# Transformer encoder and decoder layer with relative-position attention and feed-forward

A Trainium2 kernel in raw Bass, and a series of changes to it. Each change is traced through the code, then its result is given.

The kernel encodes a 77-token context, then runs a decoder layer: projections, causal self-attention, cross-attention, output projections and a feed-forward network. Each stage opens a scope of SBUF and PSUM tensors and semaphores in Core, gives each engine its own instruction stream in a block, and clears the semaphores when the block has ended. The run helper walks 512-token groups or head-pair steps with a Fori loop and an unrolled tail. Most products take operands split into high and low float32r parts; the tensor engine fills PSUM, the scalar and vector engines empty it, and the sync engine moves most data between DRAM and SBUF, much of it double-buffered. Hand-placed semaphore counts, computed from the Step index in the decoder stages, order the hand-overs.

## The inputs

The reference program's inputs, by name, type and shape:

~~~text
x: float32 [2, 2048, 512]
ctx_1024: float32 [2, 77, 512]
L0_xattn_enc_in_w: float32 [1536, 512]
L0_xattn_enc_in_b: float32 [1536]
L0_xattn_enc_out_w: float32 [512, 512]
L0_xattn_enc_out_b: float32 [512]
L0_xattn_enc_ff1_w: float32 [2048, 512]
L0_xattn_enc_ff1_b: float32 [2048]
L0_xattn_enc_ff2_w: float32 [512, 2048]
L0_xattn_enc_ff2_b: float32 [512]
L0_xattn_enc_n1_s: float32 [512]
L0_xattn_enc_n1_b: float32 [512]
L0_xattn_enc_n2_s: float32 [512]
L0_xattn_enc_n2_b: float32 [512]
L0_xattn_enc_rel: float32 [256, 16]
L0_xattn_dec_sa_in_w: float32 [1536, 512]
L0_xattn_dec_sa_in_b: float32 [1536]
L0_xattn_dec_sa_out_w: float32 [512, 512]
L0_xattn_dec_sa_out_b: float32 [512]
L0_xattn_dec_ca_in_w: float32 [1536, 512]
L0_xattn_dec_ca_in_b: float32 [1536]
L0_xattn_dec_ca_out_w: float32 [512, 512]
L0_xattn_dec_ca_out_b: float32 [512]
L0_xattn_dec_ff1_w: float32 [2048, 512]
L0_xattn_dec_ff1_b: float32 [2048]
L0_xattn_dec_ff2_w: float32 [512, 2048]
L0_xattn_dec_ff2_b: float32 [512]
L0_xattn_dec_n1_s: float32 [512]
L0_xattn_dec_n1_b: float32 [512]
L0_xattn_dec_n2_s: float32 [512]
L0_xattn_dec_n2_b: float32 [512]
L0_xattn_dec_n3_s: float32 [512]
L0_xattn_dec_n3_b: float32 [512]
L0_xattn_dec_rel_self: float32 [256, 16]
L0_xattn_dec_rel_cross: float32 [256, 16]
~~~

## The kernel

This version passes the check below. Parts that the changes do not touch are left out, as marked.

~~~python
from contextlib import ExitStack
import concourse.bass as bass
from concourse import mybir
F32 = mybir.dt.float32
F32R = mybir.dt.float32r
ALU = mybir.AluOpType
ACT = mybir.ActivationFunctionType
AX_X = mybir.AxisListType.X
P = 128
B, T, S, D, H, DFF = 2, 2048, 77, 512, 16, 2048
HD = D // H
KC = D // P
FC = DFF // P
TOK = B * T
GW = 512
NG = TOK // GW
GB = T // GW
TT = GW // P
HC = P // HD
NPAIR = H // 2
KB = T // P
SP = S + 1
VW = HD + 1
QK = 3 * HD + 1
SCALE = float(HD) ** -0.5
EPS = 1e-6
NEG = -1.0e30
GL = 384
SE = B * S
class Core:
    def __init__(self, nc):
        self.nc = nc
        self.scopes = []
    def __enter__(self):
        self.scopes.append((ExitStack(), ExitStack(), []))
        return self
    def __exit__(self, *e):
        memory, block, sems = self.scopes.pop()
        block.close()
        if sems:
            with self.nc.Block() as clearing:
                @clearing.sync
                def _(sp):
                    for sem in sems:
                        sp.sem_clear(sem)
        memory.close()
    def sb(self, name, shape, dt=F32):
        return self.scopes[-1][0].enter_context(self.nc.sbuf_tensor(name, shape, dt))
    def ps(self, name, shape):
        return self.scopes[-1][0].enter_context(self.nc.psum_tensor(name, shape, F32))
    def sem(self, name):
        self.scopes[-1][2].append(self.scopes[-1][0].enter_context(self.nc.semaphore(name)))
        return self.scopes[-1][2][-1]
    def sems(self, prefix, names):
        return {n: self.sem(f"{prefix}_{n}") for n in names.split()}
    def block(self):
        return self.scopes[-1][1].enter_context(self.nc.Block())
def raw(ap):
    return ap.bitcast(F32)
def product(pe, out, terms):
    n = 3 * len(terms)
    k = 0
    for (sh, sl), (mh, ml) in terms:
# ... lines 64 to 66 left out
    return last
def waits(engine, sem, value):
    if not (isinstance(value, int) and value <= 0):
        engine.wait_ge(sem, value)
def encoder(k, io, dr, ident, identr):
    nc = k.nc
    with k:
# ... lines 74 to 82 left out
        G = k.sb("rel_rows", [H, 5, GL])
# ... lines 84 to 110 left out
        BO = BQK + 2 * KC
        BF1 = BO + KC
        BF2 = BF1 + FC
        BCK = BF2 + KC
        UNITS = ([("mean", 0), ("var", 0)] + [("qk", m) for m in range(2 * KC)] + [("v", b) for b in range(B)]
                 + [("att", b) for b in range(B)] + [("o", m) for m in range(KC)] + [("mean", 1), ("var", 1)]
                 + [("ff1", m) for m in range(FC)] + [("ff2", m) for m in range(KC)]
                 + [("ck", m) for m in range(KC)] + [("cv", b) for b in range(B)])
        def emptied(kind, m):
            name = {"mean": "xc", "att": "otc", "o": "x1", "ff1": "hid", "ff2": "mem", "ck": "cl"}.get(kind, kind)
            return s[name], (KC if kind == "mean" else 1) * (m + 1)
        block = k.block()
        @block.sync
        def _(sp):
            sp.dma_start(xT[:], io["ctxT"]).then_inc(s["x"], 16)
            sp.dma_start(cols[:], io["enc_cols"]).then_inc(s["cols"], 16)
            sp.dma_start(G[:], io["rel_rows"]).then_inc(s["grow"], 16)
            sp.dma_start(wqkv[:], io["enc_wqkv"]).then_inc(s["wqkv"], 16)
# ... lines 129 to 133 left out
            sp.wait_ge(s["g"], 2)
            sp.dma_start(dr["rows"].ap(), G[:]).then_inc(s["gs"], 16)
            sp.wait_ge(s["gs"], 16)
            W = 5 * GL
            sp.dma_start(dr["en_B"].ap(), bass.AP(dr["rows"], 4 * GL + S - 1, [[W, H], [-1, S], [1, S]])).then_inc(s["gs"], 16)
            sp.wait_ge(s["gs"], 32)
            for j in range(HC):
# ... lines 141 to 158 left out
        def _(pool):
            pool.memset(ident[:], 0.0).then_inc(s["idz"], 1)
            pool.wait_ge(s["idz"], 1)
            pool.affine_select(out=ident[:], in_=ident[:], compare_op=ALU.not_equal, fill=1.0, base=0,
                               pattern=[[-1, P]], channel_multiplier=1).then_inc(s["id"], 1)
# ... lines 164 to 239 left out
        def _(act):
            def square_root(n):
                act.wait_ge(s["xc"], KC * (n + 1))
                act.activation(sq[:], xc[:], ACT.Square).then_inc(s["sq"], 1)
                act.wait_ge(s["var"], n + 1)
                act.activation(sd[:], sd[:], ACT.Sqrt).then_inc(s["sd"], 1)
            act.wait_ge(s["id"], 1)
            act.activation(identr[:], ident[:], ACT.Copy).then_inc(s["idr"], 1)
            square_root(0)
            for b in range(B):
                act.wait_ge(s["sub"], b + 1)
                act.activation(sc[:], sc[:], ACT.Exp).then_inc(s["ex"], 1)
            square_root(1)
        @block.vector
        def _(dve):
# ... lines 255 to 259 left out
            def ready(n):
                dve.wait_ge(s["mm"], n + 1)
            dve.wait_ge(s["gx0"], 2)
            for i, f in ((0, far_sa), (1, far_sa), (2, far_ca), (3, far_ca)):
# ... lines 264 to 268 left out
            for n, (kind, m) in enumerate(UNITS):
# ... lines 270 to 273 left out
                    for c in range(KC):
                        ins = dve.tensor_tensor(xc[:, c, :], x[:, c, :], out[:, 0:SE], ALU.subtract)
                        ins.then_inc(s["xc"], 1)
                elif kind == "var":
                    ready(n)
                    dve.tensor_scalar(sd[:], out[:, 0:SE], EPS, None, ALU.add).then_inc(s["var"], 1)
                    dve.wait_ge(s["sd"], m + 1)
                    dve.reciprocal(rs[:], sd[:]).then_inc(s["rs"], 1)
                    dve.wait_ge(s["rs"], m + 1)
                    sc0, bi0 = (N1S, N1B) if m == 0 else (N2S, N2B)
                    for c in range(KC):
                        dve.scalar_tensor_tensor(xc[:, c, :], xc[:, c, :], cols[:, sc0 + c:sc0 + c + 1], rs[:],
                                                 ALU.mult, ALU.mult).then_inc(s["hs"], 1)
# ... lines 287 to 346 left out
class SplitWeights:
# ... lines 348 to 351 left out
    def load(self, sp, n):
        if n >= 2:
            sp.wait_ge(self.s["lo"], n - 1)
        sp.dma_start(self.stage[:, n % 2, :], self.jobs[n][0]).then_inc(self.s[f"in{n % 2}"], 16)
    def split(self, eng, n):
        _, hi, lo = self.jobs[n]
        eng.wait_ge(self.s[f"in{n % 2}"], 16 * (n // 2 + 1))
        eng.tensor_copy(hi, self.stage[:, n % 2, :]).then_inc(self.s["hi"], 1)
        eng.wait_ge(self.s["hi"], n + 1)
        eng.tensor_tensor(lo, self.stage[:, n % 2, :], raw(hi), ALU.subtract).then_inc(self.s["lo"], 1)
class Norm:
    def __init__(self, k, name, sb_cols, ident):
# ... lines 364 to 367 left out
        self.rstd = k.sb(f"{name}_rstd", [P, TT])
        self.xn = k.sb(f"{name}_xn", [P, TT, D])
        self.xf = k.sb(f"{name}_xf", [P, 2, GW])
        self.hi = k.sb(f"{name}_hi", [P, 2, KC, GW], F32R)
        self.lo = k.sb(f"{name}_lo", [P, 2, KC, GW], F32R)
        self.tp = [k.ps(f"{name}_tp{i}", [P, GW]) for i in range(2)]
        self.s = k.sems(name, "stat counted aggr eps std rstd normed turned scaled hi low")
    def start(self, pe):
        pe.sem_inc(self.s["scaled"], 1)
        pe.sem_inc(self.s["low"], 1)
    def normalise(self, dve, g, x):
        s = self.s
        for i in range(TT):
            dve.bn_stats(self.stat6[:, i, :], x[:, i, :]).then_inc(s["stat"], 1)
        dve.wait_ge(s["stat"], TT * g + TT)
        dve.sem_inc(s["counted"], 1)
        for i in range(TT):
            dve.bn_aggr(self.mv[:, i, :], self.stat6[:, i, :]).then_inc(s["aggr"], 1)
        dve.wait_ge(s["aggr"], TT * g + TT)
        dve.tensor_scalar(self.std[:], self.mv[:, :, 1], EPS, None, ALU.add).then_inc(s["eps"], 1)
        dve.wait_ge(s["std"], g.n + 1)
        dve.reciprocal(self.rstd[:], self.std[:]).then_inc(s["rstd"], 1)
        dve.wait_ge(s["rstd"], g.n + 1)
        waits(dve, s["turned"], KC * g)
        for i in range(TT):
            dve.tensor_scalar(self.xn[:, i, :], x[:, i, :], self.mv[:, i, 0:1], self.rstd[:, i:i + 1],
                              ALU.subtract, ALU.mult).then_inc(s["normed"], 1)
    def root(self, act, g):
        act.wait_ge(self.s["eps"], g.n + 1)
        act.activation(self.std[:], self.std[:], ACT.Sqrt).then_inc(self.s["std"], 1)
    def transpose(self, pe, g):
        s = self.s
        pe.wait_ge(s["normed"], TT * g + TT)
        for c in range(KC):
            waits(pe, s["scaled"], KC * g + c)
            for i in range(TT):
                last = pe.transpose(self.tp[c % 2][:, i * P:(i + 1) * P], self.xn[:, i, c * P:(c + 1) * P], self.ident[:])
            last.then_inc(s["turned"], 1)
    def scale(self, act, g, par, used):
        s = self.s
        for c in range(KC):
            act.wait_ge(s["turned"], KC * g + c + 1)
            waits(act, s["low"], KC * g + c)
            act.activation(self.xf[:, c % 2, :], self.tp[c % 2][:], ACT.Identity, bias=self.cols[:, 1, c:c + 1],
                           scale=self.cols[:, 0, c:c + 1]).then_inc(s["scaled"], 1)
            act.wait_ge(s["scaled"], KC * g + c + 2)
            if c == 0:
                waits(act, *used)
            act.activation(self.hi[:, par, c, :], self.xf[:, c % 2, :], ACT.Copy).then_inc(s["hi"], 1)
# ... lines 417 to 426 left out
class Step:
    def __init__(self, t, i, unroll=2, nbuf=2):
        self.t, self.i, self.unroll, self.nbuf = t, i, unroll, nbuf
    def __add__(self, k):
# ... lines 431 to 439 left out
    @property
    def uses(self):
        return self.t * (self.unroll // self.nbuf) + self.i // self.nbuf
    def cols(self, width):
        start = self.t * (self.unroll * width) + self.i * width
        return slice(start, start + width) if isinstance(start, int) else bass.ds(start, width)
def run(engine, count, slot, unroll=2, nbuf=2):
    with engine.Fori(0, count // unroll - 1) as t:
        for i in range(unroll):
            slot(Step(t, i, unroll, nbuf), unroll)
    for i in range(unroll):
        slot(Step(count // unroll - 1, i, unroll, nbuf), unroll - 1 - i)
def decoder_qkv(k, io, dr, ident):
    nc = k.nc
    NM = 2 * KC + TT
    with k:
        wh = k.sb("qkv_wh", [P, KC, 3 * D], F32R)
        wl = k.sb("qkv_wl", [P, KC, 3 * D], F32R)
        W = SplitWeights(k, "qkv_w", [(io["sa_wqkv"][:, c], wh[:, c, :], wl[:, c, :]) for c in range(KC)], 3 * D)
# ... lines 459 to 461 left out
        x = k.sb("qkv_x", [P, 2, TT, D])
        qst = k.sb("qkv_qst", [P, 4, 2, GW], F32R)
        vst = k.sb("qkv_vst", [P, 2, NPAIR, TT, 2, VW])
        ring = [k.ps(f"qkv_ring{i}", [P, GW]) for i in range(4)]
        norm = Norm(k, "ln1", lncols, ident)
        s = k.sems("qkv", "cols x0 x1 mm hi ev one q0 q1 q2 q3 v0 v1")
        block = k.block()
        @block.sync
        def _(sp):
            def load_x(g):
                waits(sp, norm.s["normed"], TT * g - TT)
                sp.dma_start(x[:, g.par], io["x"][:, g.cols(TT), :]).then_inc(s[f"x{g.par}"], 16)
            load_x(Step(0, 0))
# ... lines 475 to 480 left out
            def slot(g, left):
                if left >= 2:
                    load_x(g + 2)
                for m in range(2 * KC):
                    sp.wait_ge(s["ev"], NM * g + m + 4)
                    c = m % KC
                    dst = dr["qk"][m // KC]
                    sp.dma_start(dst[:, c * P:(c + 1) * P, g.cols(GW)].rearrange("l p t -> p l t"),
                                 raw(qst[:, m % 4])).then_inc(s[f"q{m % 4}"], 16)
                sp.wait_ge(s["ev"], NM * g + NM + 3)
                sp.dma_start(dr["v"][:, :, g.cols(TT), :].rearrange("a p k e -> p a k e"),
                             vst[:, g.par].rearrange("p a k h e -> p a k (h e)")).then_inc(s[f"v{g.par}"], 16)
# ... lines 493 to 498 left out
        def _(pe):
            norm.start(pe)
            pe.sem_inc(s["ev"], 3)
            norm.transpose(pe, Step(0, 0))
            pe.wait_ge(W.s["lo"], KC)
            def slot(g, left):
                norm.wait_ready(pe, g)
                for m in range(NM):
                    if m == 4 and left:
                        norm.transpose(pe, g + 1)
                    waits(pe, s["ev"], NM * g + m)
                    if m < 2 * KC:
                        terms = [((wh[:, c, m * P:(m + 1) * P], wl[:, c, m * P:(m + 1) * P]), norm.pair(g.par, c))
                                 for c in range(KC)]
                    else:
                        t = slice((m - 2 * KC) * P, (m - 2 * KC + 1) * P)
                        terms = [(norm.pair(g.par, c, t), (wh[:, c, 2 * D:], wl[:, c, 2 * D:])) for c in range(KC)]
                    mm = product(pe, ring[m % 4][:], terms)
                    mm.then_inc(s["mm"], 1)
            run(pe, NG, slot)
        @block.scalar
        def _(act):
            act.wait_ge(s["cols"], 48)
            norm.root(act, Step(0, 0))
            norm.scale(act, Step(0, 0), 0, (s["mm"], 0))
            def slot(g, left):
                if left:
                    norm.root(act, g + 1)
                for m in range(2 * KC):
                    if m == 4 and left:
                        norm.scale(act, g + 1, 1 - g.par, (s["mm"], NM * g))
                    act.wait_ge(s["mm"], NM * g + m + 1)
                    waits(act, s[f"q{m % 4}"], 16 * (2 * g + m // 4))
                    act.activation(qst[:, m % 4, 0, :], ring[m % 4][:], ACT.Identity,
                                   bias=bcol[:, m:m + 1]).then_inc(s["hi"], 1)
            run(act, NG, slot)
        @block.vector
        def _(dve):
            dve.memset(vst[:, :, :, :, :, HD:VW].rearrange("p a b c d e -> p (a b c d e)"), 1.0).then_inc(s["one"], 1)
            dve.wait_ge(s["x0"], 16)
            norm.normalise(dve, Step(0, 0), x[:, 0])
            for n in range(KC):
                W.split(dve, n)
            norm.low(dve, Step(0, 0), 0)
            dve.wait_ge(s["cols"], 48)
            dve.wait_ge(s["one"], 1)
            def slot(g, left):
                if left:
                    dve.wait_ge(s[f"x{1 - g.par}"], 16 * (g + 1).uses + 16)
                    norm.normalise(dve, g + 1, x[:, 1 - g.par])
                for m in range(NM):
                    if m == 4 and left:
                        norm.low(dve, g + 1, 1 - g.par)
                    out = ring[m % 4]
                    if m < 2 * KC:
                        dve.wait_ge(s["hi"], 2 * KC * g + m + 1)
                        dve.scalar_tensor_tensor(qst[:, m % 4, 1, :], out[:], bcol[:, m:m + 1],
                                                 raw(qst[:, m % 4, 0, :]), ALU.add, ALU.subtract).then_inc(s["ev"], 1)
                    else:
                        i = m - 2 * KC
                        dve.wait_ge(s["mm"], NM * g + m + 1)
                        if i == 0:
                            waits(dve, s[f"v{g.par}"], 16 * g.uses)
                        dve.tensor_tensor(vst[:, g.par, :, i, :, 0:HD], out[:].rearrange("p (a h d) -> p a h d", a=NPAIR, h=2),
                                          bvrow[:].rearrange("p (a h d) -> p a h d", a=NPAIR, h=2), ALU.add)\
                           .then_inc(s["ev"], 1)
            run(dve, NG, slot)
def units_of(causal):
    out = []
    for g in range(GB):
# ... lines 569 to 574 left out
                c0, bias = 0, (2 * P, 0) if g == 0 else (0, 0)
            out.append((g, kb, c0, *bias))
    return out
def max_steps_of(causal):
    out = []
    if causal:
        for h in range(2):
            for qb in range(KB):
                end, chunk = (qb + 1) * P, 0
                while end > 0:
                    k0 = max(0, end - 512)
                    w = end - k0
                    near = min(w, 2 * P)
                    bias = (w - near, 2 * P - near, near) if chunk == 0 else None
# ... lines 589 to 596 left out
def attention(k, name, dr, ident, identr, causal, weights):
    nc = k.nc
    N = NPAIR * B
    nbuf, ahead = (2, 1) if causal else (4, 2)
    unroll = nbuf
    KR = P if causal else S
    NK = T if causal else SP
    NKB = KB if causal else 1
    units, msteps = units_of(causal), max_steps_of(causal)
    NU, NM = len(units), len(msteps)
    NCH = max(r[3] for _, r in msteps) + 1
    near = [u for u in range(NU) if units[u][3]]
    NB = len(near)
    ends = {max(u for u in range(NU) if units[u][0] == g): g for g in range(GB)}
    first, per = (10, 3) if causal else (0, 2)
    turn_at = NU - 2 if causal else 1
    row_after = GB - 2 if causal else 0
    steps_at = {u: range(per * (u - first), min(NM, per * (u - first + 1))) for u in range(first, NU)
                if per * (u - first) < NM}
    inits = 5 + nbuf * (1 if causal else 3)
    assert sum(len(r) for r in steps_at.values()) == NM
    with k:
        qs = [k.sb(f"{name}_q{i}", [QK, 2, T], F32R) for i in range(nbuf)]
        ks = [k.sb(f"{name}_k{i}", [QK, 2, NK], F32R) for i in range(nbuf)]
        vs = [k.sb(f"{name}_v{i}", [KR, NKB, 2, VW]) for i in range(nbuf)]
        tb = [k.sb(f"{name}_tb{i}", [KR, 2, 2 * P]) for i in range(nbuf)]
        ub = [k.sb(f"{name}_ub{i}", [P, 2, 2 * P] if causal else [P, 2, 2, SP], F32R) for i in range(nbuf)]
        pr = k.sb(f"{name}_pr", [KR, 2, 2, GW])
        part = k.sb(f"{name}_part", [P, 2, KB, NCH])
        rmax = k.sb(f"{name}_rmax", [P, 2 * KB])
        neg = k.sb(f"{name}_neg", [2 * KB, P], F32R)
        osb = k.sb(f"{name}_osb", [P, 2, GW])
        st = [k.ps(f"{name}_st{i}", [P, 2, GW]) for i in range(2)]
        mp = [k.ps(f"{name}_mp{i}", [P, 512]) for i in range(2)]
        ov = [k.ps(f"{name}_ov{i}", [P, GW]) for i in range(2)]
        s = k.sems(name, "init in0 in1 in2 in3 scores bias exp av out st0 st1 chunk red max turned neg row")
        block = k.block()
        def place(n):
            return Step(n.t, n.i // B, n.unroll // B), n.i % B
        @block.sync
        def _(sp):
            def load(n):
                pair, b = place(n)
                waits(sp, s["av"], NU * n - (nbuf - 1) * NU + 1)
                to, done = n.par, s[f"in{n.par}"]
                q, kk = dr["qk"][0], dr["qk"][1] if causal else dr["ck"].ap()[b]
                tok = slice(b * T, (b + 1) * T)
                nk = T if causal else S
                kt = tok if causal else slice(0, S)
                rows = pair.cols(2 * HD)
                for part_, hl in enumerate((0, 0, 1)):
                    sp.dma_start(raw(qs[to][part_ * HD:(part_ + 1) * HD]),
                                 q[hl, rows, tok].rearrange("(h d) t -> d h t", d=HD)).then_inc(done, 16)
                for part_, hl in enumerate((0, 1, 0)):
                    sp.dma_start(raw(ks[to][part_ * HD:(part_ + 1) * HD, :, 0:nk]),
                                 kk[hl, rows, kt].rearrange("(h d) t -> d h t", d=HD)).then_inc(done, 16)
                heads = pair.cols(2)
                if causal:
                    sp.dma_start(vs[to][:].rearrange("p k h e -> p k (h e)"),
                                 dr["v"][pair.cols(1), :, b * KB:(b + 1) * KB, :].rearrange("a p k e -> (a p) k e"))\
                      .then_inc(done, 16)
                    sp.dma_start(tb[to][:], dr["sa_T"].ap()[heads].rearrange("h p j -> p h j")).then_inc(done, 16)
                    sp.dma_start(raw(ub[to][:]), dr["sa_U"].ap()[heads].rearrange("h p j -> p h j")).then_inc(done, 16)
                else:
                    sp.dma_start(vs[to][:].rearrange("p k h e -> p k (h e)"),
                                 dr["cv"].ap()[pair.cols(1), b:b + 1].rearrange("a k p e -> (a p) k e")).then_inc(done, 16)
                    sp.dma_start(tb[to][:], dr["ca_T"].ap()[heads].rearrange("h p j -> p h j")).then_inc(done, 16)
                    for i in range(2):
                        sp.dma_start(raw(ub[to][:, i, :, 0:S]), dr["ca_U"].ap()[heads][i].rearrange("(a p) j -> p a j", p=P))\
                          .then_inc(done, 16)
            def store(n, g):
                pair, b = place(n)
                sp.wait_ge(s["out"], GB * n + g + 2)
                for h in range(2):
                    sp.dma_start(dr["o"][pair.cols(2)][h, :, b * T + g * GW:b * T + (g + 1) * GW],
                                 osb[64 * h:64 * h + VW, g % 2, :]).then_inc(s[f"st{g % 2}"], 16)
            for n in range(nbuf - 1):
                load(Step(0, n, unroll, nbuf))
            def row(n):
                sp.wait_ge(s["neg"], n.n + 1)
                sp.dma_start(raw(qs[n.par][3 * HD:QK]), raw(neg[:])).then_inc(s["row"], 16)
            row(Step(0, 0, unroll, nbuf))
            def slot(n, left):
                if left >= nbuf - 1:
                    load(n + (nbuf - 1))
                for g in range(GB):
                    store(n, g)
                    if g == row_after and left:
                        row(n + 1)
            run(sp, N, slot, unroll, nbuf)
            for i in range(2):
                sp.wait_ge(s[f"st{i}"], 16 * N * GB)
        loads = 9 if causal else 10
        def landed(eng, n):
            eng.wait_ge(s[f"in{n.par}"], 16 * loads * n.uses + 16 * loads)
        @block.gpsimd
        def _(pool):
            if weights:
                for n in range(len(weights.jobs)):
                    weights.load(pool, n)
                    if n >= 1:
                        weights.split(pool, n - 1)
                weights.split(pool, len(weights.jobs) - 1)
        @block.tensor
        def _(pe):
            for name_ in ("exp", "av", "out", "red"):
                pe.sem_inc(s[name_], 1)
            def max_step(n, a):
                if a == 0:
                    landed(pe, n)
                    waits(pe, s["neg"], n.n if causal else 0)
                mms, _ = msteps[a]
                waits(pe, s["red"], NM * n + a)
                out = mp[a % 2]
                for c0, h, qb, k0, w, bias in mms:
                    last = pe.matmul(out[:, c0:c0 + w], qs[n.par][0:3 * HD, h, qb * P:(qb + 1) * P],
                                     ks[n.par][0:3 * HD, h, k0:k0 + w], start=True, stop=bias is None)
                    if bias:
                        b0, u0, bw = bias
                        rhs = ub[n.par][:, h, u0:u0 + bw] if causal else ub[n.par][:, h, u0, :]
                        last = pe.matmul(out[:, b0:b0 + bw], identr[:], rhs, start=False, stop=True)
                last.then_inc(s["chunk"], 1)
            def turn(n, between):
                pe.wait_ge(s["max"], n.n + 1)
                if between:
                    pe.wait_ge(s["red"], NM * n + NM + 2)
                pe.transpose(mp[0][0:2 * KB, 0:P], rmax[:], ident[:]).then_inc(s["turned"], 1)
                if not causal:
                    pe.wait_ge(s["neg"], n.n + 1)
            def scores(n, u):
                g, kb, c0, _, _ = units[u]
                if u == 0:
                    pe.wait_ge(s["row"], 16 * n + 16)
                waits(pe, s["exp"], NU * n + u)
                w = GW - c0
                for h in range(2):
                    last = pe.matmul(st[u % 2][0:KR, h, 0:w], ks[n.par][:, h, kb * P:kb * P + KR],
                                     qs[n.par][:, h, g * GW + c0:(g + 1) * GW], start=True, stop=True)
                last.then_inc(s["scores"], 1)
            def values(n, u):
                g, kb, c0, _, _ = units[u]
                if kb == 0:
                    waits(pe, s["out"], GB * n + g)
                pe.wait_ge(s["exp"], NU * n + u + 2)
                stop = u in ends
                for h in range(2):
                    last = pe.matmul(ov[g % 2][64 * h:64 * h + VW, c0:GW], vs[n.par][:, kb, h, :],
                                     pr[:, u % 2, h, 0:GW - c0], start=(kb == 0), stop=stop)
                last.then_inc(s["av"], 1)
            pe.wait_ge(s["init"], inits)
            for n in range(ahead):
                for a in range(NM):
                    max_step(Step(0, n, unroll, nbuf), a)
                if n == 0:
                    turn(Step(0, 0, unroll, nbuf), False)
            scores(Step(0, 0, unroll, nbuf), 0)
            def slot(n, left):
                for u in range(NU):
                    if u + 1 < NU:
                        scores(n, u + 1)
                    elif left:
                        scores(n + 1, 0)
                    if u == turn_at and left:
                        turn(n + 1, not causal and left >= ahead)
                    if left >= ahead:
                        for a in steps_at.get(u, ()):
                            max_step(n + ahead, a)
                    values(n, u)
            run(pe, N, slot, unroll, nbuf)
        @block.scalar
        def _(act):
            def slot(n, left):
                for u in range(NU):
                    w = GW - units[u][2]
                    if u in near:
                        act.wait_ge(s["bias"], NB * n + near.index(u) + 1)
                    else:
                        act.wait_ge(s["scores"], NU * n + u + 1)
                    waits(act, s["av"], NU * n + u)
                    act.activation(pr[:, u % 2, :, 0:w], st[u % 2][0:KR, :, 0:w], ACT.Exp,
                                   scale=SCALE).then_inc(s["exp"], 1)
            run(act, N, slot, unroll, nbuf)
        @block.vector
        def _(dve):
            for t in ks:
                dve.memset(raw(t[3 * HD:QK]), 1.0).then_inc(s["init"], 1)
            dve.memset(part[:], NEG).then_inc(s["init"], 1)
            if not causal:
                for t, u_ in zip(ks, ub):
                    dve.memset(raw(t[0:3 * HD, :, S:SP]), 0.0).then_inc(s["init"], 1)
                    dve.memset(raw(u_[:, :, :, S:SP]), 0.0).then_inc(s["init"], 1)
            for t in ov:
                dve.memset(t[:], 0.0).then_inc(s["init"], 1)
            for t in mp:
                dve.memset(t[:], 0.0).then_inc(s["init"], 1)
            dve.wait_ge(s["init"], inits)
            def reduce(n, a):
                _, (w, h, qb, chunk) = msteps[a]
                dve.wait_ge(s["chunk"], NM * n + a + 1)
                if a == 0:
                    waits(dve, s["max"], n.n)
                if causal:
                    dve.tensor_reduce(part[:, h, qb, chunk:chunk + 1], mp[a % 2][:, 0:w], AX_X, ALU.max)\
                       .then_inc(s["red"], 1)
                else:
                    dve.tensor_reduce(part[:, :, qb:qb + 2, 0], mp[a % 2][:].rearrange("p (h i k) -> p h i k", h=2, i=2)[:, :, :, 0:w],
                                      AX_X, ALU.max).then_inc(s["red"], 1)
                if a == NM - 1:
                    dve.wait_ge(s["red"], NM * n + NM + 1)
                    waits(dve, s["turned"], n.n)
                    dve.tensor_reduce(rmax[:], part[:].rearrange("p h b c -> p (h b) c"), AX_X, ALU.max)\
                       .then_inc(s["max"], 1)
            def negate(n):
                dve.wait_ge(s["turned"], n.n + 1)
                waits(dve, s["row"], 16 * n)
                dve.tensor_scalar(neg[:], mp[0][0:2 * KB, 0:P], -1.0, None, ALU.mult).then_inc(s["neg"], 1)
            def bias(n, u):
                _, _, _, w, t0 = units[u]
                if w:
# ... lines 816 to 818 left out
            def empty(n, u):
                if u in ends:
                    g = ends[u]
                    dve.wait_ge(s["av"], NU * n + u + 2)
                    waits(dve, s[f"st{g % 2}"], (32 * GB // 2) * n + 32 * (g // 2))
                    dve.tensor_copy(osb[:, g % 2, :], ov[g % 2][:]).then_inc(s["out"], 1)
            for n in range(ahead):
                for a in range(NM):
# ... lines 827 to 830 left out
            def slot(n, left):
                for u in range(NU):
                    if u + 1 < NU:
                        bias(n, u + 1)
                    elif left:
                        bias(n + 1, 0)
                    if u == turn_at and left:
                        negate(n + 1)
                    if u:
                        empty(n, u - 1)
                    if left >= ahead:
                        for a in steps_at.get(u, ()):
                            reduce(n + ahead, a)
                empty(n, NU - 1)
            run(dve, N, slot, unroll, nbuf)
def attention_out(k, name, io, dr, ident, w, src, dst, wq):
    nc = k.nc
    wo_h, wo_l = w
    with k:
        ot = k.sb(f"{name}o_ot", [P, 2, KC, GW])
# ... lines 851 to 859 left out
        if wq:
            lncols = k.sb(f"{name}o_lncols", [P, 2, KC])
            bcol = k.sb(f"{name}o_bcol", [P, KC])
            qst = k.sb(f"{name}o_qst", [P, 2, 2, GW], F32R)
            qps = [k.ps(f"{name}_qps{i}", [P, GW]) for i in range(2)]
            norm = Norm(k, f"{name}_ln", lncols, ident)
            sq = k.sems(f"{name}q", "mm hi ev held q0 q1")
        block = k.block()
        ncol = 48 if wq else 16
        @block.sync
        def _(sp):
            E = T * B // P * H
            for h in range(H):
                sp.dma_start(sums[h * P // H:(h + 1) * P // H],
                             dr["o"][h, HD].rearrange("(e t) -> e t", t=E)).then_inc(s["sums"], 16)
            sp.dma_start(brow[:], io[f"{name}_bo"].partition_broadcast(P)).then_inc(s["cols"], 16)
            if wq:
                sp.dma_start(lncols[:], io["ln2"]).then_inc(s["cols"], 16)
                sp.dma_start(bcol[:], io["ca_bq"]).then_inc(s["cols"], 16)
            sp.wait_ge(s["inv"], 1)
            sp.dma_start(dr["inv"].ap().rearrange("h (e t) -> (h e) t", t=E), inv[:]).then_inc(s["invst"], 16)
            sp.wait_ge(s["invst"], 16)
            def load_o(g):
                waits(sp, s["lo"], KC * g - KC)
# ... lines 884 to 897 left out
            def store_y(g):
                sp.wait_ge(s["y"], TT * g + TT)
                sp.dma_start(dst[:, g.cols(TT), :], y[:, g.par]).then_inc(s[f"st{g.par}"], 16)
            store_y(Step(0, 0))
            def slot(g, left):
                if left >= 2:
                    load_o(g + 2)
                if left >= 1:
                    store_y(g + 1)
                if left >= 2:
                    load_y(g + 2)
                if wq:
                    for m in range(KC):
                        sp.wait_ge(sq["ev"], KC * g + m + 2)
                        sp.sem_inc(sq["held"], 1)
                        sp.dma_start(dr["qk"][0][:, m * P:(m + 1) * P, g.cols(GW)].rearrange("l p t -> p l t"),
                                     raw(qst[:, m % 2])).then_inc(sq[f"q{m % 2}"], 16)
            run(sp, NG, slot)
            for i in range(2):
                sp.wait_ge(s[f"st{i}"], 16 * NG // 2)
                if wq:
                    sp.wait_ge(sq[f"q{i}"], 16 * NG * KC // 2)
        @block.gpsimd
        def _(pool):
            pool.wait_ge(s["cols"], ncol)
            def slot(g, left):
                pool.wait_ge(s[f"y{g.par}"], 16 * g.uses + 16)
                for i in range(TT):
                    pool.tensor_tensor(y[:, g.par, i, :], y[:, g.par, i, :], brow[:], ALU.add).then_inc(s["biased"], 1)
            run(pool, NG, slot)
# ... lines 928 to 943 left out
            def slot(g, left):
                if left:
                    project(g + 1)
                if wq:
                    norm.wait_ready(pe, g)
                    for m in range(KC):
                        waits(pe, sq["ev"], KC * g + m)
                        cols = slice(m * P, (m + 1) * P)
                        product(pe, qps[m % 2][:], [((wq[0][:, c, cols], wq[1][:, c, cols]), norm.pair(g.par, c))
                                                    for c in range(KC)]).then_inc(sq["mm"], 1)
                    if left:
                        norm.transpose(pe, g + 1)
# ... lines 956 to 970 left out
            def slot(g, left):
                if wq and left:
                    norm.root(act, g + 1)
                if wq:
                    for m in range(KC):
                        act.wait_ge(sq["mm"], KC * g + m + 1)
                        waits(act, sq[f"q{m % 2}"], 32 * g + 16 * (m // 2))
                        act.activation(qst[:, m % 2, 0, :], qps[m % 2][:], ACT.Identity,
                                       bias=bcol[:, m:m + 1]).then_inc(sq["hi"], 1)
                if left >= 2:
                    high(g + 2)
                if wq and left:
                    norm.scale(act, g + 1, 1 - g.par, (sq["mm"], KC * g))
# ... lines 984 to 1011 left out
            def slot(g, left):
                if left:
                    residual(g + 1)
                if wq:
                    for m in range(KC):
                        dve.wait_ge(sq["hi"], KC * g + m + 1)
                        dve.scalar_tensor_tensor(qst[:, m % 2, 1, :], qps[m % 2][:], bcol[:, m:m + 1],
                                                 raw(qst[:, m % 2, 0, :]), ALU.add, ALU.subtract).then_inc(sq["ev"], 1)
                if left >= 2:
                    divide(g + 2)
                if wq and left:
                    norm.low(dve, g + 1, 1 - g.par)
            run(dve, NG, slot)
def feed_forward(k, io, dr, ident, w1, w2, W2, src):
    nc = k.nc
    with k:
# ... lines 1028 to 1032 left out
        hh = k.sb("ff_hh", [P, 2, GW], F32R)
        hl = k.sb("ff_hl", [P, 2, GW], F32R)
        fps = [k.ps(f"ff_f{i}", [P, GW]) for i in range(2)]
        ops = [k.ps(f"ff_o{i}", [P, D]) for i in range(4)]
        norm = Norm(k, "ff_ln", lncols, ident)
        s = k.sems("ff", "cols y0 y1 mm relu hi lo used biased y st0 st1")
        block = k.block()
        @block.sync
        def _(sp):
            def load_y(g):
                waits(sp, s[f"st{g.par}"], 16 * g.uses)
                sp.dma_start(y[:, g.par], src[:, g.cols(TT), :]).then_inc(s[f"y{g.par}"], 16)
            load_y(Step(0, 0))
            sp.dma_start(lncols[:], io["ln3"]).then_inc(s["cols"], 16)
            sp.dma_start(b1[:], io["ff_b1"]).then_inc(s["cols"], 16)
            sp.dma_start(b2[:], io["ff_b2"].partition_broadcast(P)).then_inc(s["cols"], 16)
            def slot(g, left):
                if left:
                    load_y(g + 1)
                sp.wait_ge(s["y"], TT * g + TT)
                sp.dma_start(io["out"][:, g.cols(TT), :], y[:, g.par]).then_inc(s[f"st{g.par}"], 16)
            run(sp, NG, slot)
            for i in range(2):
                sp.wait_ge(s[f"st{i}"], 16 * NG // 2)
        @block.gpsimd
        def _(pool):
            for n in range(len(W2.jobs)):
                W2.load(pool, n)
                if n:
                    W2.split(pool, n - 1)
            W2.split(pool, len(W2.jobs) - 1)
            pool.wait_ge(s["cols"], 48)
            def slot(g, left):
                pool.wait_ge(norm.s["normed"], TT * g + TT)
                for i in range(TT):
                    pool.tensor_tensor(y[:, g.par, i, :], y[:, g.par, i, :], b2[:], ALU.add).then_inc(s["biased"], 1)
            run(pool, NG, slot)
        @block.tensor
        def _(pe):
# ... lines 1072 to 1093 left out
            def slot(g, left):
                for f in range(FC):
                    if f + 1 < FC:
                        first(g, f + 1)
                    elif left:
                        first(g + 1, 0)
                    if f == 4 and left:
                        norm.transpose(pe, g + 1)
                    if g.i == 0 and not isinstance(g.t, int):
                        pe.wait_ge(W2.s["lo"], 2 * f + 2)
                    second(g, f)
            run(pe, NG, slot)
        @block.scalar
        def _(act):
            act.wait_ge(s["cols"], 48)
            norm.root(act, Step(0, 0))
            norm.scale(act, Step(0, 0), 0, (s["mm"], 0))
            def slot(g, left):
                for f in range(FC):
                    if f == 1 and left:
                        norm.root(act, g + 1)
                    if f == 5 and left:
                        norm.scale(act, g + 1, 1 - g.par, (s["mm"], FC * g))
                    act.wait_ge(s["mm"], FC * g + f + 1)
                    waits(act, s["lo"], FC * g + f)
                    act.activation(hf[:, f % 2, :], fps[f % 2][:], ACT.Relu, bias=b1[:, f:f + 1]).then_inc(s["relu"], 1)
                    act.wait_ge(s["relu"], FC * g + f + 2)
                    waits(act, s["used"], FC * g + f)
                    act.activation(hh[:, f % 2, :], hf[:, f % 2, :], ACT.Copy).then_inc(s["hi"], 1)
            run(act, NG, slot)
        @block.vector
        def _(dve):
            dve.wait_ge(s["cols"], 48)
            dve.wait_ge(s["y0"], 16)
            norm.normalise(dve, Step(0, 0), y[:, 0])
            norm.low(dve, Step(0, 0), 0)
            def slot(g, left):
                for f in range(FC):
                    if f == 1 and left:
                        dve.wait_ge(s[f"y{1 - g.par}"], 16 * (g + 1).uses + 16)
                        norm.normalise(dve, g + 1, y[:, 1 - g.par])
                    if f == 5 and left:
                        norm.low(dve, g + 1, 1 - g.par)
                    dve.wait_ge(s["hi"], FC * g + f + 1)
                    dve.tensor_tensor(hl[:, f % 2, :], hf[:, f % 2, :], raw(hh[:, f % 2, :]), ALU.subtract)\
                       .then_inc(s["lo"], 1)
                dve.wait_ge(s["used"], FC * g + FC + 1)
                for i in range(TT):
                    dve.wait_ge(s["biased"], TT * g + i + 1)
                    dve.tensor_tensor(y[:, g.par, i, :], ops[i][:], y[:, g.par, i, :], ALU.add).then_inc(s["y"], 1)
            run(dve, NG, slot)
def transformer(nc, io):
    k = Core(nc)
    scratch = lambda name, shape: nc.dram_tensor(f"scratch_{name}", shape, F32, kind="Internal")
# ... lines 1148 to 1187 left out
def kernel(**inputs):
# ... lines 1189 to 1238 left out
    io = {n: nc.dram_tensor(f"in_{n}", v.shape, mybir.dt.from_np(v.dtype), kind="ExternalInput").ap()
          for n, v in arrays.items()}
    io["out"] = nc.dram_tensor("out_y", (P, NG * TT, D), F32, kind="ExternalOutput").ap()
# ... lines 1242 to 1245 left out
~~~

## The check

Each version is built for the chip and then run in the instruction-level simulator with its race detector on. The run must end, and the outputs must be finite and agree with the reference within bounds. A version can fail by a data race (a PSUM bank conflict among them), a semaphore race, a deadlock, NaN or inf, wrong values, a read of memory that it has not written, or a refusal by the build. The simulator fills memory that was never written with NaN and refuses most reads of bytes that still belong to an earlier tile.

## Change 1, to the kernel above

~~~diff
--- before.py
+++ after.py
@@ -444,7 +444,9 @@
         start = self.t * (self.unroll * width) + self.i * width
         return slice(start, start + width) if isinstance(start, int) else bass.ds(start, width)
 def run(engine, count, slot, unroll=2, nbuf=2):
-    with engine.Fori(0, count // unroll - 1) as t:
+    for i in range(unroll):
+        slot(Step(0, i, unroll, nbuf), unroll)
+    with engine.Fori(1, count // unroll - 1) as t:
         for i in range(unroll):
             slot(Step(t, i, unroll, nbuf), unroll)
     for i in range(unroll):
@@ -1099,7 +1101,7 @@
                         first(g + 1, 0)
                     if f == 4 and left:
                         norm.transpose(pe, g + 1)
-                    if g.i == 0 and not isinstance(g.t, int):
+                    if isinstance(g.n, int) and g.n == 0:
                         pe.wait_ge(W2.s["lo"], 2 * f + 2)
                     second(g, f)
             run(pe, NG, slot)
~~~

The change peels the first trip of run out of the Fori, which now starts at 1, and makes feed_forward wait on W2.s["lo"] only in group 0. Two things are to be checked: whether the group 0 waits on W2.s["lo"] cover every later second(g, f), and whether each slot still runs once per step, in order, with correct counts when Step carries the integer 0.

In group 0 the tensor engine meets `pe.wait_ge(W2.s["lo"], 2 * f + 2)` directly before `second(g, f)`, for f = 0 to 15, so the last wait asks for 32. `split` raises `lo` once per job, after waiting for that job's `hi`, and the count falls only at `sem_clear` in `__exit__`. For groups 1 to 7, `second(g, f)` stands behind the group 0 wait for the same f in the one tensor stream. A count that cannot fall needs no second wait.

`count // unroll` is 4 for NG = 8, 8 for the 16 causal steps and 4 for the 16 cross steps. The tail issues t = `count // unroll - 1`, so the Fori bound is excluded. The order is now t = 0, then 1 to 2 (1 to 6 for causal), then 3 (7): each step once, with `left` still `unroll` outside the tail.

With t = 0, `cols` returns a slice starting at `i * width`, `uses` is `i // nbuf`, and `waits` skips only values at or below 0, which any semaphore satisfies.

Verdict: it passes the check.

Result: the version passed the check.

## Change 2, to the kernel above

~~~diff
--- before.py
+++ after.py
@@ -1109,9 +1109,9 @@
             norm.root(act, Step(0, 0))
             norm.scale(act, Step(0, 0), 0, (s["mm"], 0))
             def slot(g, left):
+                if left:
+                    norm.root(act, g + 1)
                 for f in range(FC):
-                    if f == 1 and left:
-                        norm.root(act, g + 1)
                     if f == 5 and left:
                         norm.scale(act, g + 1, 1 - g.par, (s["mm"], FC * g))
                     act.wait_ge(s["mm"], FC * g + f + 1)
~~~

The change moves the scalar engine's norm.root(act, g + 1) in feed_forward from f == 1 to before the loop over f. Two things are to be checked: whether the vector engine can raise norm.s["eps"] for group g + 1 before the scalar engine has raised s["hi"] for f == 0 of group g, and whether norm.std is free for the in-place square root at that point.

In group 0 the vector engine has run `norm.normalise(dve, Step(0, 0), y[:, 0])`, so `norm.s["eps"]` is 1. Its `normalise` for group 1 stands at `f == 1`, behind `dve.wait_ge(s["hi"], FC * g + f + 1)` of f = 0, which asks for 1. The scalar engine raises `s["hi"]` with the Copy into `hh`, inside the loop over f. It now reaches `norm.root(act, g + 1)` first, and `root` waits for `eps` at 2.

The circle is closed: the scalar engine waits for `eps` 2 from the vector engine, and the vector engine waits for `hi` 1 from the scalar engine. No subtraction of the vector engine raises `s["lo"]`. `normed` stays at 4, so the gpsimd wait `TT * g + TT` for group 1, which is 8, never passes either.

`std` itself is free there. `normalise` waits for `rstd` after each `reciprocal`, so the next `eps` comes after the old `std` was read. The square root would be safe, but its wait is never met and the kernel deadlocks.

Verdict: it deadlocks.

Result: the version deadlocked.

~~~text
DeadlockException: Deadlock detected!
simulate(): machine quiescent with 46 timeline(s) still parked — deadlock:
  core 0 I-11613: parked on SemWait { wait: SyncWait { sync_type: semaphore, id: 124, ant_name: Some("ff_ln_normed"), wait_mode: sem_ge_reg, wait_value: None, wait_reg: Some("Pool_tmp_11610") }, receive_overhead_ns: 35 }
  core 0 I-11614: parked on DeviceAcquire { device: Engine { engine: Pool, component: WAIT_STAGE }, role: OTHER, parts: DeviceParts { mask: 65535, mode: 0 } }
  core 0 I-11615: parked on DeviceAcquire { device: Engine { engine: Pool, component: WAIT_STAGE }, role: OTHER, parts: DeviceParts { mask: 65535, mode: 0 } }
  core 0 I-11616: parked on DeviceAcquire { device: Engine { engine: Pool, component: WAIT_STAGE }, role: OTHER, parts: DeviceParts { mask: 65535, mode: 0 } }
[cut]
~~~

## Change 3, on top of change 1

~~~diff
--- before.py
+++ after.py
@@ -623,7 +623,7 @@
         vs = [k.sb(f"{name}_v{i}", [KR, NKB, 2, VW]) for i in range(nbuf)]
         tb = [k.sb(f"{name}_tb{i}", [KR, 2, 2 * P]) for i in range(nbuf)]
         ub = [k.sb(f"{name}_ub{i}", [P, 2, 2 * P] if causal else [P, 2, 2, SP], F32R) for i in range(nbuf)]
-        pr = k.sb(f"{name}_pr", [KR, 2, 2, GW])
+        pr = k.sb(f"{name}_pr", [KR, 4, 2, GW])
         part = k.sb(f"{name}_part", [P, 2, KB, NCH])
         rmax = k.sb(f"{name}_rmax", [P, 2 * KB])
         neg = k.sb(f"{name}_neg", [2 * KB, P], F32R)
@@ -633,6 +633,12 @@
         ov = [k.ps(f"{name}_ov{i}", [P, GW]) for i in range(2)]
         s = k.sems(name, "init in0 in1 in2 in3 scores bias exp av out st0 st1 chunk red max turned neg row")
         block = k.block()
+        end = Step(N // unroll - 1, unroll - 1, unroll, nbuf)
+        def before(n, u, lag, what):
+            if u >= lag:
+                what(n, u - lag)
+            elif not (isinstance(n.n, int) and n.n == 0):
+                what(n + (-1), NU + u - lag)
         def place(n):
             return Step(n.t, n.i // B, n.unroll // B), n.i % B
         @block.sync
@@ -763,10 +769,17 @@
                     if left >= ahead:
                         for a in steps_at.get(u, ()):
                             max_step(n + ahead, a)
-                    values(n, u)
+                    before(n, u, 1, values)
             run(pe, N, slot, unroll, nbuf)
+            values(end, NU - 1)
         @block.scalar
         def _(act):
+            def empty(n, u):
+                if u in ends:
+                    g = ends[u]
+                    act.wait_ge(s["av"], NU * n + u + 2)
+                    waits(act, s[f"st{g % 2}"], (32 * GB // 2) * n + 32 * (g // 2))
+                    act.activation(osb[:, g % 2, :], ov[g % 2][:], ACT.Copy).then_inc(s["out"], 1)
             def slot(n, left):
                 for u in range(NU):
                     w = GW - units[u][2]
@@ -774,10 +787,13 @@
                         act.wait_ge(s["bias"], NB * n + near.index(u) + 1)
                     else:
                         act.wait_ge(s["scores"], NU * n + u + 1)
-                    waits(act, s["av"], NU * n + u)
-                    act.activation(pr[:, u % 2, :, 0:w], st[u % 2][0:KR, :, 0:w], ACT.Exp,
+                    waits(act, s["av"], NU * n + u - 2)
+                    act.activation(pr[:, u % 4, :, 0:w], st[u % 2][0:KR, :, 0:w], ACT.Exp,
                                    scale=SCALE).then_inc(s["exp"], 1)
+                    before(n, u, 2, empty)
             run(act, N, slot, unroll, nbuf)
+            empty(end, NU - 2)
+            empty(end, NU - 1)
         @block.vector
         def _(dve):
             for t in ks:
@@ -843,7 +859,6 @@
                     if left >= ahead:
                         for a in steps_at.get(u, ()):
                             reduce(n + ahead, a)
-                empty(n, NU - 1)
             run(dve, N, slot, unroll, nbuf)
 def attention_out(k, name, io, dr, ident, w, src, dst, wq):
     nc = k.nc
~~~

The change gives pr four slots, runs values one unit later, adds a scalar-engine empty two units behind, and drops the vector engine's final empty call. Two things are to be checked: whether the wait on av for NU * n + u - 2 frees pr[:, u % 4] before Exp writes it, and whether each finished ov group is copied to osb and counted in out exactly once.

`Exp` now writes `pr[:, u % 4, :, 0:w]`, while `values` still reads `pr[:, u % 2, h, 0:GW - c0]`. In step 0, unit 4 writes slot 0 and waits for `av` at 4 - 2 = 2. `av` starts at 1, so 2 means only that `values` of unit 0 is done. But `values` of unit 2 also reads slot 0. The tensor stream issues `scores(n, 4)` at u = 3 ahead of `before(n, 3, 1, values)`, which is `values` of unit 2. Neither the unit 4 scores nor `av` 2 therefore covers that read, and `Exp` may overwrite `pr` under it. Unit 2 would also multiply slot 0 although its own probabilities are in slot 2.

The vector engine keeps `if u: empty(n, u - 1)`, and the scalar engine copies every group too. A group ending before NU - 1 is copied to `osb` twice and raises `out` by 2. Group 0's 512 queries need four key blocks, so the scalar copy follows `Exp` of unit 5 or later. The race on `pr` comes first.

Verdict: it fails with a data race.

Result: the version failed with a data race.

~~~text
RaceCondition: Single-core race (core 0)
WRITE(sa_pr) without proper synchronization with prior op READ(sa_pr) which is PE instruction #1728, but this WRITE is only synchronized with PE instructions through #1727.
Prior Instruction I-3632 :  PE Matmult wait:S[sa_exp]>=4 out=[dt.float32@sa_ov0_set+256:[[512, 33], [1, 256]]] in=[dt.float32@sa_pr_set:[[4096, 128], [1, 256]], dt.float32@sa_v0_set+132:[[1056, 128], [1, 33]]] start_tensor_calc=False stop_tensor_calc=False tile_size=(128, 64) tile_position=(0, 0) 
Current Instruction I-6602 : ACT Activation wait:S[sa_av]>=2 out=[dt.float32@sa_pr_set:[[4096, 128], [1, 1024]]] in=[dt.float32@sa_st0_set:[[1024, 128], [1, 1024]], 0, 0.1767766952966369, 0] func=ActivationFunctionType.Exp  update:S[sa_exp]++1
~~~

## Change 4, on top of change 1

~~~diff
--- before.py
+++ after.py
@@ -580,8 +580,8 @@
 def max_steps_of(causal):
     out = []
     if causal:
-        for h in range(2):
-            for qb in range(KB):
+        for half, h in ((0, 0), (0, 1), (1, 0), (1, 1)):
+            for qb in range(half * KB // 2, (half + 1) * KB // 2):
                 end, chunk = (qb + 1) * P, 0
                 while end > 0:
                     k0 = max(0, end - 512)
@@ -606,15 +606,17 @@
     NKB = KB if causal else 1
     units, msteps = units_of(causal), max_steps_of(causal)
     NU, NM = len(units), len(msteps)
+    late = next((a for a, (mms, _) in enumerate(msteps) if mms[0][2] >= KB // 2), None) if causal else None
     NCH = max(r[3] for _, r in msteps) + 1
     near = [u for u in range(NU) if units[u][3]]
     NB = len(near)
     ends = {max(u for u in range(NU) if units[u][0] == g): g for g in range(GB)}
-    first, per = (10, 3) if causal else (0, 2)
-    turn_at = NU - 2 if causal else 1
+    first, last = (6, NU - 4) if causal else (0, NU)
+    turn_at = last + 1 if causal else 1
     row_after = GB - 2 if causal else 0
-    steps_at = {u: range(per * (u - first), min(NM, per * (u - first + 1))) for u in range(first, NU)
-                if per * (u - first) < NM}
+    steps_at = {u: range(NM * (u - first) // (last - first), NM * (u - first + 1) // (last - first))
+                for u in range(first, last)}
+    halves = [slice(0, T // 2), slice(T // 2, T)] if causal else [slice(0, T)]
     inits = 5 + nbuf * (1 if causal else 3)
     assert sum(len(r) for r in steps_at.values()) == NM
     with k:
@@ -631,7 +633,7 @@
         st = [k.ps(f"{name}_st{i}", [P, 2, GW]) for i in range(2)]
         mp = [k.ps(f"{name}_mp{i}", [P, 512]) for i in range(2)]
         ov = [k.ps(f"{name}_ov{i}", [P, GW]) for i in range(2)]
-        s = k.sems(name, "init in0 in1 in2 in3 scores bias exp av out st0 st1 chunk red max turned neg row")
+        s = k.sems(name, "init in0 in1 in2 in3 rest0 rest1 scores bias exp av out st0 st1 chunk red max turned neg row")
         block = k.block()
         def place(n):
             return Step(n.t, n.i // B, n.unroll // B), n.i % B
@@ -681,16 +683,17 @@
             def slot(n, left):
                 if left >= nbuf - 1:
                     load(n + (nbuf - 1))
-                for g in range(GB):
-                    store(n, g)
+                for g in range(-1, GB):
+                    if g >= 0:
+                        store(n, g)
                     if g == row_after and left:
                         row(n + 1)
             run(sp, N, slot, unroll, nbuf)
             for i in range(2):
                 sp.wait_ge(s[f"st{i}"], 16 * N * GB)
-        loads = 9 if causal else 10
-        def landed(eng, n):
-            eng.wait_ge(s[f"in{n.par}"], 16 * loads * n.uses + 16 * loads)
+        loads, rest = (7, 8) if causal else (10, 0)
+        def landed(eng, n, name_, count):
+            eng.wait_ge(s[f"{name_}{n.par}"], 16 * count * n.uses + 16 * count)
         @block.gpsimd
         def _(pool):
             if weights:
@@ -705,8 +708,10 @@
                 pe.sem_inc(s[name_], 1)
             def max_step(n, a):
                 if a == 0:
-                    landed(pe, n)
+                    landed(pe, n, "in", loads)
                     waits(pe, s["neg"], n.n if causal else 0)
+                if a == late:
+                    landed(pe, n, "rest", rest)
                 mms, _ = msteps[a]
                 waits(pe, s["red"], NM * n + a)
                 out = mp[a % 2]
~~~

The change reorders the causal max steps by query half, respaces steps_at and turn_at, and splits the landed wait between in and new rest semaphores. Two things are to be checked: whether the DMAs in load raise in and rest by the 7 and 8 transfers per step that landed expects, and whether every max step of n + 1 is issued before turn(n + 1).

A causal `load` issues three transfers into `qs`, three into `ks`, and one each into `vs`, `tb` and `ub`. All nine use `done`, which is `s[f"in{n.par}"]`, so `in0` climbs to 144. `landed(pe, n, "in", loads)` with `loads` = 7 waits for 112. Any seven of the nine can supply that count: the first seven, or the last seven with two `qs` parts missing. The Trainium skill's DMA page says completion is not FIFO per issuing engine, so the wait does not name the bytes it guards. `max_step` then reads `qs`, `ks` and `ub`. This is a semaphore race on `in0`.

`rest0` is not raised by `load` at all, although the wait for a = `late` asks for 128. That second fault would stall the tensor engine, but a = 0 comes first.

`steps_at` runs from u = 6 to NU - 5 with bounds that telescope from 0 to NM. `turn_at` is NU - 3, so every `max_step` of n + 1 is issued before `turn(n + 1)`; that place holds.

Verdict: it fails with a semaphore race.

Result: the version failed with a semaphore race.

~~~text
SemaphoreRace: PE (I-3417) waits for semaphore $182 sa_in0 >= 112, which can be met by SP (I-3073) (incremented it to 16), SP (I-3074) (incremented it to 32), SP (I-3075) (incremented it to 48), SP (I-3076) (incremented it to 64), SP (I-3077) (incremented it to 80), SP (I-3078) (incremented it to 96), SP (I-3079) (incremented it to 112) and also by SP (I-3075) (incremented it to 48), SP (I-3076) (incremented it to 64), SP (I-3077) (incremented it to 80), SP (I-3078) (incremented it to 96), SP (I-3079) (incremented it to 112), SP (I-3080) (incremented it to 128), SP (I-3081) (incremented it to 144): on hardware the wait may pass after either.
~~~

## Change 5, to the kernel above

~~~diff
--- before.py
+++ after.py
@@ -656,7 +656,6 @@
                                  dr["v"][pair.cols(1), :, b * KB:(b + 1) * KB, :].rearrange("a p k e -> (a p) k e"))\
                       .then_inc(done, 16)
                     sp.dma_start(tb[to][:], dr["sa_T"].ap()[heads].rearrange("h p j -> p h j")).then_inc(done, 16)
-                    sp.dma_start(raw(ub[to][:]), dr["sa_U"].ap()[heads].rearrange("h p j -> p h j")).then_inc(done, 16)
                 else:
                     sp.dma_start(vs[to][:].rearrange("p k h e -> p k (h e)"),
                                  dr["cv"].ap()[pair.cols(1), b:b + 1].rearrange("a k p e -> (a p) k e")).then_inc(done, 16)
~~~

The change removes the DMA that loads dr["sa_U"] into ub for causal attention and leaves the rest of load and the value of loads as they were. Two things are to be checked: whether ub holds written data when max_step multiplies identr by it, and whether the remaining causal transfers raise in0 and in1 to the count that landed waits for.

The causal `load` filled `ub` with the removed line; the memset of `ub` stands under `if not causal:`. `max_step` multiplies `identr` by `ub[n.par][:, h, u0:u0 + bw]`, so the causal maxima would read bytes that nothing shown in `attention` has written. That is one fault, but a wait stands in front of it.

The remaining causal transfers are three into `qs`, three into `ks`, one into `vs` and one into `tb`: eight, or 128 on `in0`. `loads` is still 9, and for step 0 `uses` is 0, so `landed` waits for 144 before the first matmul of `max_step`.

With `nbuf` = 2 the sync engine issues only the load of step 0 and then enters `row`, which waits for `neg` at 1. `negate` raises `neg` after `turned`, and the tensor engine raises `turned` in `turn`, behind its wait on `in0`. The next load on `in0`, that of step 2, stands behind `row` in the sync stream. The tensor engine waits for sync, sync for vector and vector for tensor: a deadlock.

Verdict: it deadlocks.

Result: the version deadlocked.

~~~text
DeadlockException: Deadlock detected!
simulate(): machine quiescent with 52 timeline(s) still parked — deadlock:
  core 0 I-2492: parked on SemWait { wait: SyncWait { sync_type: semaphore, id: 197, ant_name: Some("sa_neg"), wait_mode: sem_ge_imm, wait_value: Some(1), wait_reg: None }, receive_overhead_ns: 0 }
  core 0 I-2775: parked on DeviceAcquire { device: Engine { engine: PE, component: WAIT_STAGE }, role: OTHER, parts: DeviceParts { mask: 65535, mode: 0 } }
  core 0 I-2775: parked on SemWait { wait: SyncWait { sync_type: semaphore, id: 182, ant_name: Some("sa_in0"), wait_mode: sem_ge_imm, wait_value: Some(144), wait_reg: None }, receive_overhead_ns: 29 }
  core 0 I-2776: parked on DeviceAcquire { device: Engine { engine: PE, component: WAIT_STAGE }, role: OTHER, parts: DeviceParts { mask: 65535, mode: 0 } }
[cut]
~~~
